# A change to a kernel

A Trainium2 kernel in raw Bass. Each change is traced through the code before it is run; then its result is given, and at the end why.

## The inputs

From the reference program:

~~~python
kernel_name = 'mk_cond_resid_d2_seqx_r2_36115d'
_drawn_inputs = setup_inputs
def setup_inputs(seed: int=0):
    np.random.seed(seed)
    _w = jnp.asarray
    def _rec_inputs():
        import jax
        import jax.numpy as jnp
        _rk = jax.random.key(seed)
        x = -7.109e-05 + 0.9999 * jax.random.normal(jax.random.fold_in(_rk, 1), (32, 128, 1024), jnp.float32)
        _lenS = 128 - jax.random.randint(jax.random.fold_in(_rk, 7), (32,), 0, max(1, 128 // 4) + 1, jnp.int32)
        _lenS2 = 128 - jax.random.randint(jax.random.fold_in(_rk, 8), (32,), 0, max(1, 128 // 4) + 1, jnp.int32)
        itok_B_1_198 = jax.random.randint(jax.random.fold_in(_rk, 11), (32,), 1, 199, jnp.int32)
        cond_1 = jax.random.uniform(jax.random.fold_in(_rk, 12), (32, 1), jnp.float32, 0.0, 1.37214)
        return (x, itok_B_1_198, cond_1)
    x, itok_B_1_198, cond_1 = _rec_inputs()
    def _L0_cond_setup():
        import jax, jax.numpy as jnp
        import numpy as np
        B, C, T = (128, 128, 1024)
        S, D = (200, 128)
        key = jax.random.key(seed)
        k1, k2, k3 = jax.random.split(key, 3)
        x = jax.random.normal(k1, (B, C, T), dtype=jnp.float32)
        conditions = jax.random.randint(k2, (B,), 0, S, dtype=jnp.int64)
        weights = jax.random.normal(k3, (S, C, D), dtype=jnp.float32) / jnp.sqrt(jnp.float32(C))
        return {'x': x, 'conditions': conditions, 'weights': weights}
    _L0_cond_all = _L0_cond_setup()
    _L0_cond_in = {k: v for k, v in _L0_cond_all.items() if k in ('weights',)}
    del _L0_cond_all
    def _L1_cond_setup():
        import jax, jax.numpy as jnp
        import numpy as np
        B, S, D_MODEL, NHEAD = (4, 1024, 1024, 16)
        HEAD_DIM = D_MODEL // NHEAD
        key = jax.random.key(seed)
        ks = jax.random.split(key, 6)
        scale = 1.0 / np.sqrt(D_MODEL)
        return {'hidden_states': jax.random.normal(ks[0], (B, S, D_MODEL), dtype=jnp.float32), 'attention_precision': jax.random.uniform(ks[1], (B, 1, 1), dtype=jnp.float32, minval=0.5, maxval=2.0), 'Wq': jax.random.normal(ks[2], (D_MODEL, D_MODEL), dtype=jnp.float32) * scale, 'Wk': jax.random.normal(ks[3], (D_MODEL, D_MODEL), dtype=jnp.float32) * scale, 'Wv': jax.random.normal(ks[4], (D_MODEL, D_MODEL), dtype=jnp.float32) * scale, 'Wo': jax.random.normal(ks[5], (D_MODEL, D_MODEL), dtype=jnp.float32) * scale}
    _L1_cond_all = _L1_cond_setup()
    _L1_cond_in = {k: v for k, v in _L1_cond_all.items() if k in ('Wq', 'Wk', 'Wv', 'Wo')}
    del _L1_cond_all
    return {'x': x, 'itok_B_1_198': itok_B_1_198, 'cond_1': cond_1, 'L0_cond_weights': _L0_cond_in['weights'], 'L1_cond_Wq': _L1_cond_in['Wq'], 'L1_cond_Wk': _L1_cond_in['Wk'], 'L1_cond_Wv': _L1_cond_in['Wv'], 'L1_cond_Wo': _L1_cond_in['Wo']}
def setup_inputs(seed=0):
    import zlib
    import numpy as np
    out = dict(_drawn_inputs(seed))
    spreads = {}
    factors = {}
    for name, (base, spread) in spreads.items():
        noise = np.random.default_rng([zlib.crc32(name.encode()), seed]).standard_normal(out[name].shape)
        drawn = base * np.exp(spread * noise) if base else spread * noise
        out[name] = jnp.asarray(drawn.astype(out[name].dtype))
    for name, factor in factors.items():
        out[name] = (out[name] * factor).astype(out[name].dtype)
    return out
~~~

## The kernel

This version passes the check below.

~~~python
from contextlib import ExitStack
import numpy as np
import concourse.bass as bass
from concourse import mybir
B, S, D, H, HD = 32, 128, 1024, 16, 64
GB = 4
NG = B // GB
T = GB * S
DC = D // 128
NC = 4
NW = 200
NEG = -3.0e38
def cond_attention(nc, x, idx, cond, w0, wq, wk, wv, wo, mask_d, ident_d, out):
    f32, f32r, i32 = mybir.dt.float32, mybir.dt.float32r, mybir.dt.int32
    ACT, ALU, AX = mybir.ActivationFunctionType, mybir.AluOpType, mybir.AxisListType.X
    pe, act, dve, pool, sp = nc.tensor, nc.scalar, nc.vector, nc.gpsimd, nc.sync
    x1_d = nc.dram_tensor("x1_scratch", [B, 128, D], f32).ap()
    xt_d = nc.dram_tensor("xt_scratch", [NG, 128, DC * T], f32).ap()
    at_d = nc.dram_tensor("at_scratch", [NG, 128, DC * T], f32).ap()
    ctx = ExitStack()
    with ctx:
        def sb(name, shape, dt=f32):
            return ctx.enter_context(nc.sbuf_tensor("t_" + name, shape, dt))
        def pb(name):
            return ctx.enter_context(nc.psum_tensor("p_" + name, [128, 512], f32))
        def sem(name):
            return ctx.enter_context(nc.semaphore(name))
        WH = [sb(f"WH{n}", [128, DC, 512], f32r) for n in range(3)]
        WL = [sb(f"WL{n}", [128, DC, 512], f32r) for n in range(3)]
        XH = sb("XH", [128, DC, T], f32r)
        XL = sb("XL", [128, DC, T], f32r)
        XS = sb("XS", [128, DC, T])
        VH = sb("VH", [128, GB, 512], f32r)
        VL = sb("VL", [128, GB, 512], f32r)
        QH = sb("QH", [128, T], f32r)
        QL = sb("QL", [128, T], f32r)
        KH = sb("KH", [128, GB, 256], f32r)
        KL = sb("KL", [128, GB, 256], f32r)
        xr = [sb(f"xr{n}", [128, D]) for n in range(2)]
        xh = sb("xh", [128, 512], f32r)
        xl = sb("xl", [128, 512], f32r)
        wr = [sb(f"wr{n}", [128, 128]) for n in range(2)]
        wh = sb("wh", [128, 128], f32r)
        wl = sb("wl", [128, 128], f32r)
        WR = [sb(f"WR{n}", [128, 512]) for n in range(3)]
        SS = [sb(f"SS{n}", [128, 2, 128]) for n in range(2)]
        PP = [sb(f"PP{n}", [128, 2, 128]) for n in range(4)]
        PTH = [sb(f"PTH{n}", [128, 2, 128], f32r) for n in range(2)]
        PTL = [sb(f"PTL{n}", [128, 2, 128], f32r) for n in range(2)]
        AT = [sb(f"AT{n}", [128, T]) for n in range(2)]
        mask = sb("mask", [128, 128])
        ident = sb("ident", [128, 128])
        beta = sb("beta", [128, B])
        ix = sb("ix", [1, B], i32)
        ix2 = sb("ix2", [1, B], i32)
        st = sb("st", [128, GB, 8])
        PJ = [pb("PJ0"), pb("PJ1")]
        SC = [pb("SC0"), pb("SC1")]
        PT = [pb("PT0"), pb("PT1")]
        PV = pb("PV")
        LP = pb("LP")
        class Count:
            def __init__(self, name):
                self.sem, self.n = sem(name), 0
            def done(self, ins, by=1):
                ins.then_inc(self.sem, by)
                self.n += by
                return (self.sem, self.n)
        c_pe, c_act, c_dve = Count("pe_done"), Count("act_done"), Count("dve_done")
        waited = {}
        def wait(eng, *marks):
            for m in marks:
                if m is None:
                    continue
                key = (id(eng), id(m[0]))
                if waited.get(key, 0) < m[1]:
                    waited[key] = m[1]
                    eng.wait_ge(m[0], m[1])
        def PE(ins):
            return c_pe.done(ins)
        def A(ins):
            return c_act.done(ins)
        def V(ins):
            return c_dve.done(ins)
        l_xs = Count("load_xs")
        l_x = [Count(f"load_x{n}") for n in range(2)]
        l_w = [Count(f"load_w{n}") for n in range(2)]
        l_xsb = [Count(f"load_xs_b{b}") for b in range(GB)]
        l_wr = [Count(f"load_wr{n}") for n in range(3)]
        l_c = [Count(f"load_c{n}") for n in range(4)]
        l_x1 = [Count(f"load_x1_{n}") for n in range(2)]
        s_xt = Count("store_xt")
        s_x1 = [Count(f"store_x1_{n}") for n in range(2)]
        s_at = [Count(f"store_at{n}") for n in range(2)]
        s_out = [Count(f"store_out{n}") for n in range(2)]
        def split(dst_h, dst_l, src, src_ready, dst_free, later=1):
            free = list(dst_free)
            wait(act, *src_ready, *free)
            ms = [A(act.activation(dst_h, src, ACT.Copy))]
            def low():
                wait(dve, *src_ready, *free, ms[0])
                ms.append(V(dve.tensor_tensor(dst_l, src, dst_h.bitcast(f32), ALU.subtract)))
            if later:
                at(place[0] + later, low)
            else:
                low()
            return ms
        m_mask = l_c[0].done(sp.dma_start(mask[:], mask_d), 16)
        m_ident = l_c[1].done(sp.dma_start(ident[:], ident_d), 16)
        m_ix = l_c[2].done(sp.dma_start(ix[:], idx), 16)
        m_b = l_c[3].done(sp.dma_start(beta[:], cond.to_broadcast([128, B])), 16)
        wait(dve, m_ix)
        m = V(dve.tensor_scalar(ix2[:], ix[:], 0, NW, ALU.is_lt, ALU.mult))
        wait(dve, m)
        m = V(dve.tensor_tensor(ix[:], ix[:], ix2[:], ALU.add))
        wait(dve, m)
        m_ix = V(dve.tensor_scalar(ix2[:], ix[:], 0, NW - 1, ALU.max, ALU.min))
        wait(dve, m_b)
        m_beta = V(dve.tensor_scalar(beta[:], beta[:], 4.0, None, ALU.min))
        m_kz = V(dve.memset(KH[:].bitcast(f32), 0.0))
        m_kz = V(dve.memset(KL[:].bitcast(f32), 0.0))
        free_wr = [[], [], []]
        w_ready = [[None] * DC for _ in range(3)]
        w_free = [[] for _ in range(3)]
        n_wr = [0]
        def load_weight(slot, src, half, d):
            n = n_wr[0] % 3
            n_wr[0] += 1
            wait(sp, *free_wr[n])
            loaded = l_wr[n].done(sp.dma_start(WR[n][:], src[d * 128:(d + 1) * 128, half * 512:(half + 1) * 512]), 16)
            def finish():
                ms = split(WH[slot][:, d, :], WL[slot][:, d, :], WR[n][:], [loaded], w_free[slot])
                free_wr[n] = ms
                w_ready[slot][d] = ms
            return finish
        todo = []
        place = [0]
        order = [0]
        def at(p, stage):
            order[0] += 1
            todo.append((max(p, place[0]), order[0], stage))
        def hook():
            place[0] += 1
            while True:
                ready = [t for t in todo if t[0] <= place[0]]
                if not ready:
                    return
                t = min(ready)
                todo.remove(t)
                t[2]()
        def weights_at(p, slot, src, half, every=2, lag=3):
            for d in range(DC):
                def start(d=d, p=p):
                    fin = load_weight(slot, src, half, d)
                    at(p + every * d + lag, fin)
                at(p + every * d, start)
        x_free, w0_free = [[], []], [[], []]
        h_free, wh_free, lp_free = [[]], [[]], [[]]
        xs_free = [[] for _ in range(GB)]
        xs_ready = [[] for _ in range(GB)]
        def layer0(g, b, load_p, p, offsets=(3, 4, 6, 8, 11)):
            bb, z = g * GB + b, b % 2
            xb, wb = xr[z], wr[z]
            box = {"x1": [None, None]}
            def load():
                wait(sp, *x_free[z])
                box["x"] = l_x[z].done(sp.dma_start(xb[:], x[bb]), 16)
                wait(sp, m_ix, *w0_free[z])
                r = sp.value_load(ix2[0:1, bb:bb + 1], min_val=0, max_val=NW - 1)
                box["w"] = l_w[z].done(sp.dma_start(wb[:], w0[bass.ds(r, 1), :, :].rearrange("o c d -> (o c) d")), 16)
            def split_w():
                box["ws"] = split(wh[:], wl[:], wb[:], [box["w"]], wh_free[0])
                w0_free[z] = box["ws"]
                split_x(0)
            def split_x(h):
                box["xs"] = split(xh[:], xl[:], xb[:, h * 512:(h + 1) * 512], [box["x"]], h_free[0])
            def half_a(h):
                c = slice(h * 512, (h + 1) * 512)
                wait(pe, *box["ws"], *box["xs"], *lp_free[0])
                pe.matmul(LP[:], wh[:], xh[:], start=True, stop=False)
                pe.matmul(LP[:], wh[:], xl[:], start=False, stop=False)
                mm = PE(pe.matmul(LP[:], wl[:], xh[:], start=False, stop=True))
                h_free[0] = [mm]
                wait(dve, mm)
                box["x1"][h] = V(dve.tensor_tensor(xb[:, c], LP[:], xb[:, c], ALU.add))
                lp_free[0] = [box["x1"][h]]
                if h == 1:
                    wh_free[0] = [mm]
                    wait(sp, *box["x1"])
                    box["st"] = s_x1[z].done(sp.dma_start(x1_d[bb], xb[:]), 16)
            def half_b(h):
                wait(pe, box["x1"][h], m_ident)
                for k in range(4):
                    t = h * 4 + k
                    mm = pe.transpose(LP[:, k * 128:(k + 1) * 128], xb[:, t * 128:(t + 1) * 128], ident[:])
                mm = PE(mm)
                wait(act, mm, *xs_free[b])
                ev = A(act.activation(XS[:, h * 4:h * 4 + 4, b * 128:(b + 1) * 128],
                                      LP[:].rearrange("p (k s) -> p k s", k=4), ACT.Copy))
                lp_free[0] = [ev]
                xs_ready[b].append(ev)
                if h == 1:
                    x_free[z] = [mm, box["st"]]
                    if b == GB - 1:
                        wait(sp, *[m for r in xs_ready for m in r])
                        st_xt.append(s_xt.done(sp.dma_start(xt_d[g], XS[:].rearrange("p d t -> p (d t)")), 16))
            at(load_p, load)
            at(p, split_w)
            at(p + offsets[0], lambda: half_a(0))
            at(p + offsets[1], lambda: split_x(1))
            at(p + offsets[2], lambda: half_b(0))
            at(p + offsets[3], lambda: half_a(1))
            at(p + offsets[4], lambda: half_b(1))
        st_xt = []
        x_ready = [[None] * GB for _ in range(DC)]
        def split_xt(d, free):
            ready = [m for r in xs_ready for m in r]
            ms = split(XH[:, d, :], XL[:, d, :], XS[:, d, :], ready, free)
            for b in range(GB):
                x_ready[d][b] = ms
            return ms
        def split_xt_batch(b, free, later=1):
            cols = slice(b * 128, (b + 1) * 128)
            ms = split(XH[:, :, cols], XL[:, :, cols], XS[:, :, cols], xs_ready[b], free, later)
            for d in range(DC):
                x_ready[d][b] = ms
            return ms
        def reload_xs(src, g, marks, extra=()):
            wait(sp, *marks, *extra)
            m = l_xs.done(sp.dma_start(XS[:].rearrange("p d t -> p (d t)"), src[g]), 16)
            for b in range(GB):
                xs_ready[b][:] = [m]
        nblk = [0]
        pj_free = [[], []]
        def block(lhs, rhs, ready):
            n = nblk[0] % 2
            nblk[0] += 1
            wait(pe, *pj_free[n])
            for d in range(DC):
                wait(pe, *ready(d))
                (lh, ll), (rh, rl) = lhs(d), rhs(d)
                pe.matmul(PJ[n][:], lh, rh, start=(d == 0), stop=False)
                pe.matmul(PJ[n][:], lh, rl, start=False, stop=False)
                mm = pe.matmul(PJ[n][:], ll, rh, start=False, stop=(d == DC - 1))
                if d == DC - 1:
                    mm = PE(mm)
                hook()
            return n, mm
        v_ready, v_free = [None] * GB, [[] for _ in range(GB)]
        q_ready, k_ready = [None], [None]
        q_free, k_free = [[]], [[]]
        def row_block(slot, b):
            cols = slice(b * 128, (b + 1) * 128)
            return block(lambda d: (XH[:, d, cols], XL[:, d, cols]),
                         lambda d: (WH[slot][:, d, :], WL[slot][:, d, :]),
                         lambda d: [*w_ready[slot][d], *x_ready[d][b]])
        def col_block(slot, c):
            cols = slice(c * 128, (c + 1) * 128)
            return block(lambda d: (WH[slot][:, d, cols], WL[slot][:, d, cols]),
                         lambda d: (XH[:, d, :], XL[:, d, :]),
                         lambda d: [*w_ready[slot][d], *[m for b in range(GB) for m in x_ready[d][b]]])
        def v_block(b, later):
            n, mm = row_block(2, b)
            w_free[2] = [mm]
            def empty():
                v_ready[b] = split(VH[:, b, :], VL[:, b, :], PJ[n][:], [mm], v_free[b])
                pj_free[n] = v_ready[b]
            if later:
                at(place[0] + later, empty)
            else:
                empty()
        def q_empty(g, n, mm):
            w_free[0] = [mm]
            wait(dve, mm, m_beta)
            pj = PJ[n][:].rearrange("p (b s) -> p b s", b=GB)
            sc = V(dve.tensor_tensor(pj, pj, beta[:, g * GB:(g + 1) * GB].unsqueeze(2).to_broadcast([128, GB, 128]), ALU.mult))
            q_ready[0] = split(QH[:], QL[:], PJ[n][:], [sc], q_free[0])
            pj_free[n] = q_ready[0]
        def k_empty(n, mm):
            w_free[1] = [mm]
            pj = PJ[n][:].rearrange("p (b s) -> p b s", b=GB)
            free = list(k_free[0])
            wait(act, mm, m_kz, *free)
            parts = [(slice(64 * h, 64 * h + 64), slice(128 * h, 128 * h + 128)) for h in range(2)]
            ms = [A(act.activation(KH[r, :, k], pj[r], ACT.Copy)) for r, k in parts]
            def low():
                wait(dve, mm, *free)
                for h, (r, k) in enumerate(parts):
                    wait(dve, ms[h])
                    ms.append(V(dve.tensor_tensor(KL[r, :, k], pj[r], KH[r, :, k].bitcast(f32), ALU.subtract)))
            at(place[0] + 1, low)
            k_ready[0] = ms
            pj_free[n] = ms
        def last_blocks(g, c):
            banks = [nblk[0] % 2, (nblk[0] + 1) % 2]
            nblk[0] += 2
            cols = slice(c * 128, (c + 1) * 128)
            def step(slot, d):
                n = banks[slot]
                if d == 0:
                    wait(pe, *pj_free[n])
                wait(pe, *w_ready[slot][d], *[m for b in range(GB) for m in x_ready[d][b]])
                lh, ll, rh, rl = WH[slot][:, d, cols], WL[slot][:, d, cols], XH[:, d, :], XL[:, d, :]
                pe.matmul(PJ[n][:], lh, rh, start=(d == 0), stop=False)
                pe.matmul(PJ[n][:], lh, rl, start=False, stop=False)
                mm = pe.matmul(PJ[n][:], ll, rh, start=False, stop=(d == DC - 1))
                if slot == 1:
                    mm = PE(mm)
                    split_xt(d, [mm])
                elif d == DC - 1:
                    mm = PE(mm)
                hook()
                return mm
            for i in range(DC + 2):
                if i < DC:
                    mm = step(0, i)
                    if i == DC - 1:
                        q_empty(g, banks[0], mm)
                if i >= 2:
                    mm = step(1, i - 2)
            k_empty(banks[1], mm)
        sc_free, pt_free = [[], []], [[], []]
        pv_free = [[]]
        ss_free, pp_free, pth_free = [[], []], [[] for _ in range(GB)], [[], []]
        at_free = [[], []]
        n_at = [0]
        at_done = [[] for _ in range(NG)]
        def attention(g, ph, c, p0, places=(0, 2, 4, 5), lags=(2, 4, 5, 8)):
            an = n_at[0] % 2
            n_at[0] += 1
            ev = []
            def unit(u):
                z, o = u % 2, (u % 2) * 256
                box = {}
                bank = SC[z]
                def scores():
                    cols = slice(u * 128, (u + 1) * 128)
                    wait(pe, *q_ready[0], *k_ready[0], *sc_free[z])
                    pe.matmul(bank[:, 0:256], QH[:, cols], KH[:, u, :], start=True, stop=False)
                    pe.matmul(bank[:, 0:256], QH[:, cols], KL[:, u, :], start=False, stop=False)
                    mm = PE(pe.matmul(bank[:, 0:256], QL[:, cols], KH[:, u, :], start=False, stop=True))
                    if u == GB - 1:
                        q_free[0], k_free[0] = [mm], [mm]
                    wait(dve, mm, m_mask, *ss_free[z])
                    ms = V(dve.scalar_tensor_tensor(
                        out=SS[z][:], in0=bank[:, 0:256].rearrange("p (h k) -> p h k", h=2), scalar=HD ** -0.5,
                        in1=mask[:].unsqueeze(1).to_broadcast([128, 2, 128]), op0=ALU.mult, op1=ALU.add))
                    sc_free[z] = [ms]
                    wait(dve, ms)
                    mx = V(dve.tensor_reduce(st[:, u, 0:2], SS[z][:], AX, ALU.max, negate=True))
                    box["mx"] = mx
                def exps():
                    wait(act, box["mx"], *pp_free[u])
                    for h in range(2):
                        me = A(act.activation(PP[u][:, h, :], SS[z][:, h, :], ACT.Exp, bias=st[:, u, h:h + 1],
                                              scale=1.0, accum_out=st[:, u, 2 + h:3 + h]))
                    ss_free[z] = [me]
                    box["e"] = me
                def norm():
                    wait(dve, box["e"])
                    m = V(dve.reciprocal(st[:, u, 4:6], st[:, u, 2:4]))
                    wait(dve, m)
                    box["n"] = V(dve.tensor_tensor(PP[u][:], PP[u][:],
                                                   st[:, u, 4:6].unsqueeze(2).to_broadcast([128, 2, 128]), ALU.mult))
                def turn():
                    wait(pe, box["n"], m_ident, *pt_free[z])
                    pe.transpose(PT[z][:, 0:128], PP[u][:, 0, :], ident[:])
                    mm = PE(pe.transpose(PT[z][:, 128:256], PP[u][:, 1, :], ident[:]))
                    pp_free[u] = [mm]
                    pt = PT[z][:, 0:256].rearrange("p (h k) -> p h k", h=2)
                    box["p"] = split(PTH[z][:], PTL[z][:], pt, [mm], pth_free[z])
                    pt_free[z] = box["p"]
                def values():
                    cc = slice(c * 128, (c + 1) * 128)
                    wait(pe, *box["p"], *v_ready[u], *pv_free[0])
                    out_ = PV[:, o:o + 256]
                    pe.matmul(out_, VH[:, u, cc], PTH[z][:].rearrange("p h k -> p (h k)"), start=True, stop=False)
                    pe.matmul(out_, VH[:, u, cc], PTL[z][:].rearrange("p h k -> p (h k)"), start=False, stop=False)
                    mm = PE(pe.matmul(out_, VL[:, u, cc], PTH[z][:].rearrange("p h k -> p (h k)"), start=False, stop=True))
                    pth_free[z] = [mm]
                    v_free[u] = [mm]
                    if u % 2:
                        pv = PV[:].rearrange("p (u h k) -> p u h k", u=2, h=2)
                        dst = AT[an][:].rearrange("p (b s) -> p b s", b=GB)[:, u - 1:u + 1, :]
                        wait(act, mm, *at_free[an])
                        e0 = A(act.activation(dst[0:64], pv[0:64, :, 0, :], ACT.Copy))
                        wait(dve, mm, *at_free[an])
                        e1 = V(dve.tensor_copy(dst[64:128], pv[64:128, :, 1, :]))
                        ev.extend([e0, e1])
                        pv_free[0] = [e0, e1]
                    if u == GB - 1:
                        wait(sp, *ev)
                        j = ph * NC + c
                        m = s_at[an].done(sp.dma_start(at_d[g][:, j * T:(j + 1) * T], AT[an][:]), 16)
                        at_free[an] = [m]
                        at_done[g].append(m)
                p = p0 + places[u]
                at(p, scores)
                at(p + lags[0], exps)
                at(p + lags[1], norm)
                at(p + lags[2], turn)
                at(p + lags[3], values)
            for u in range(GB):
                unit(u)
        FIRST = 8
        layer0(0, 0, 0, 1, offsets=(2, 3, 4, 6, 7))
        weights_at(1, 2, wv, 0, every=1, lag=1)
        for b in range(1, GB):
            layer0(0, b, 1 if b == 1 else 8 * b, FIRST + 8 * b - 8, offsets=(2, 3, 4, 6, 8))
        weights_at(FIRST + 4, 0, wq, 0)
        weights_at(FIRST + 21, 1, wk, 0)
        while place[0] < FIRST:
            hook()
        for ph in range(2):
            for g in range(NG):
                first, last = ph == 0 and g == 0, g == NG - 1
                base = place[0]
                xs_read = [m for d in range(DC) for m in (x_ready[d][0] or ())]
                if ph == 0 and not last:
                    if not first:
                        for b in range(GB):
                            xs_free[b] = xs_read + st_xt[-1:]
                            xs_ready[b][:] = []
                            layer0(g + 1, b, base + 2 + 18 * b, base + 8 + 18 * b)
                elif ph == 0:
                    reload_xs(xt_d, 0, xs_read, st_xt)
                elif not last:
                    reload_xs(xt_d, g + 1, xs_read)
                else:
                    reload_xs(at_d, 0, xs_read, at_done[0])
                for b in range(GB):
                    if first:
                        xs_free[b] = split_xt_batch(b, [], later=0)
                    v_block(b, 4 if b == 0 and not first else 0)
                if first:
                    for b in range(GB):
                        xs_free[b] = [*xs_free[b], *st_xt]
                        xs_ready[b][:] = []
                        layer0(1, b, place[0] + 1 + 12 * b, place[0] + 3 + 12 * b, offsets=(3, 4, 6, 8, 10))
                if last:
                    weights_at(place[0] + 2, 2, *((wv, 1) if ph == 0 else (wo, 0)))
                for c in range(NC - 1):
                    n, mm = col_block(0, c)
                    q_empty(g, n, mm)
                    n, mm = col_block(1, c)
                    k_empty(n, mm)
                    attention(g, ph, c, place[0] + 3)
                last_blocks(g, NC - 1)
                attention(g, ph, NC - 1, place[0] + 3)
                if last:
                    weights_at(place[0] + 2, 0, *((wq, 1) if ph == 0 else (wo, 1)))
                if last and ph == 0:
                    weights_at(place[0] + 18, 1, wk, 1)
        x1_free = [x_free[0], x_free[1]]
        o_free = [[], []]
        n_out = 0
        xs_read = [m for d in range(DC) for m in x_ready[d][0]]
        stored_x1 = [(c.sem, c.n) for c in s_x1]
        def xs_batch(g, b, marks):
            wait(sp, *marks, *at_done[g])
            cols = slice(b * 128, (b + 1) * 128)
            src = at_d[g].rearrange("p (d t) -> p d t", d=DC)[:, :, cols]
            xs_ready[b][:] = [l_xsb[b].done(sp.dma_start(XS[:, :, cols], src), 16)]
        for b in range(GB):
            xs_batch(1, b, xs_read)
        for g in range(NG):
            turns = [(b, h) for b in range(GB) for h in range(2)]
            if g == 0:
                turns.sort(key=lambda t: t[1])
            for b, half in turns:
                bb, slot = g * GB + b, (2, 0)[half]
                i = n_out % 2
                n_out += 1
                cols = slice(half * 512, (half + 1) * 512)
                wait(sp, *x1_free[i], *stored_x1)
                loaded = l_x1[i].done(sp.dma_start(xr[i][:, 0:512], x1_d[bb][:, cols]), 16)
                n, mm = row_block(slot, b)
                wait(dve, mm, loaded, *(o_free[i] or at_free[i]))
                ev = V(dve.tensor_tensor(AT[i][:], PJ[n][:], xr[i][:, 0:512], ALU.add))
                pj_free[n], x1_free[i] = [ev], [ev]
                wait(sp, ev)
                o_free[i] = [s_out[i].done(sp.dma_start(out[bb][:, cols], AT[i][:]), 16)]
                if half == 1 and g + 1 < NG:
                    ms = split_xt_batch(b, [mm])
                    if g + 2 < NG:
                        at(place[0] + 2, lambda g=g, b=b, ms=ms: xs_batch(g + 2, b, ms))
        for c in [*s_out, *s_at, *s_x1, s_xt]:
            wait(sp, (c.sem, c.n))
_OUT = ((B, S, D), "float32")
def kernel(x, itok_B_1_198, cond_1, L0_cond_weights, L1_cond_Wq, L1_cond_Wk, L1_cond_Wv, L1_cond_Wo):
    import concourse.bacc as bacc
    from concourse.bass_utils import run_bass_kernel_spmd
    f = np.float32
    rows = np.arange(128)
    arrays = {
        "x": np.ascontiguousarray(x),
        "idx": np.ascontiguousarray(itok_B_1_198).reshape(1, B),
        "cond": np.ascontiguousarray(cond_1).reshape(1, B),
        "w0": np.ascontiguousarray(L0_cond_weights),
        "wq": np.ascontiguousarray(np.asarray(L1_cond_Wq).T),
        "wk": np.ascontiguousarray(np.asarray(L1_cond_Wk).T),
        "wv": np.ascontiguousarray(np.asarray(L1_cond_Wv).T),
        "wo": np.ascontiguousarray(np.asarray(L1_cond_Wo).T),
        "mask": np.where(rows[None, :] <= rows[:, None], f(0), f(NEG)).astype(f),
        "ident": np.eye(128, dtype=f),
    }
    nc = bacc.Bacc("TRN2", target_bir_lowering=False, num_devices=1)
    args = [nc.dram_tensor(n, a.shape, mybir.dt.from_np(a.dtype), kind="ExternalInput").ap() for n, a in arrays.items()]
    out = nc.dram_tensor("out", _OUT[0], mybir.dt.from_np(np.dtype(_OUT[1])), kind="ExternalOutput").ap()
    cond_attention(nc, *args, out)
    r = run_bass_kernel_spmd(nc, [arrays], core_ids=[0])
    return r.results[0]["out"]
~~~

## The check

Each version is built for the chip and then run in the instruction-level simulator with its race detector on. The run must end, and the outputs must be finite and agree with the reference within bounds. A version can fail by a data race, a semaphore race, a deadlock, NaN or inf, wrong values, a read of memory that it has not written, or a refusal by the build. The simulator fills memory that was never written with NaN and refuses most reads of bytes that still belong to an earlier tile. The race detector takes semaphore waits and drains, with what follows from them, as order. Queue order serves between TensorE's matmuls and transposes, except in the row-tile case below; on another engine it does not order a compute instruction's write after an earlier compute instruction's read, whatever the distance. It also counts as data races, when nothing orders them, two engines on one PSUM bank and 32-partition quadrant, reads included; two matmuls from different row tiles of one tiling mode into one bank and quadrant; and two Pool instructions in which different Q7 cores both read or both write the same 16 partitions, the cores being counted from each operand's start partition. A wait on an engine's compute instruction covers its earlier compute instructions. Most reads of SBUF or PSUM bytes last written under another tensor's name are refused, padding included.

## Change 1, to the kernel above

~~~diff
--- before.py
+++ after.py
@@ -269,8 +269,10 @@
                 at(place[0] + later, empty)
             else:
                 empty()
-        def q_empty(g, n, mm):
+        def q_empty(g, n, mm, later=0):
             w_free[0] = [mm]
+            at(place[0] + later, lambda: q_empty_now(g, n, mm)) if later else q_empty_now(g, n, mm)
+        def q_empty_now(g, n, mm):
             wait(dve, mm, m_beta)
             pj = PJ[n][:].rearrange("p (b s) -> p b s", b=GB)
             sc = V(dve.tensor_tensor(pj, pj, beta[:, g * GB:(g + 1) * GB].unsqueeze(2).to_broadcast([128, GB, 128]), ALU.mult))
@@ -325,7 +327,7 @@
         at_free = [[], []]
         n_at = [0]
         at_done = [[] for _ in range(NG)]
-        def attention(g, ph, c, p0, places=(0, 2, 4, 5), lags=(2, 4, 5, 8)):
+        def attention(g, ph, c, p0, places=(0, 3, 6, 8), lags=(2, 4, 5, 8)):
             an = n_at[0] % 2
             n_at[0] += 1
             ev = []
@@ -384,8 +386,7 @@
                         dst = AT[an][:].rearrange("p (b s) -> p b s", b=GB)[:, u - 1:u + 1, :]
                         wait(act, mm, *at_free[an])
                         e0 = A(act.activation(dst[0:64], pv[0:64, :, 0, :], ACT.Copy))
-                        wait(dve, mm, *at_free[an])
-                        e1 = V(dve.tensor_copy(dst[64:128], pv[64:128, :, 1, :]))
+                        e1 = A(act.activation(dst[64:128], pv[64:128, :, 1, :], ACT.Copy))
                         ev.extend([e0, e1])
                         pv_free[0] = [e0, e1]
                     if u == GB - 1:
@@ -441,7 +442,7 @@
                     weights_at(place[0] + 2, 2, *((wv, 1) if ph == 0 else (wo, 0)))
                 for c in range(NC - 1):
                     n, mm = col_block(0, c)
-                    q_empty(g, n, mm)
+                    q_empty(g, n, mm, 4)
                     n, mm = col_block(1, c)
                     k_empty(n, mm)
                     attention(g, ph, c, place[0] + 3)
~~~

### Trace

1. The diff, in order.
- `q_empty` gains `later`; it sets `w_free[0]` at once and may put `q_empty_now` (scale in PJ, split into QH/QL) on the hook schedule.
- `attention` has `places` (0,3,6,8) instead of (0,2,4,5). This shifts SC, SS, PP, st, PT, PTH/PTL, PV, AT and the `at_d` store.
- In `values`, `e1` (PV partitions 64-127 to AT) moves from DVE to ACT, and its DVE wait is removed.
- For c = 0..2, `q_empty` is called with 4.

2. Deferred Q. Let P be `place[0]` after a K block. The next `col_block(0, c)` ends at P+8, so `q_empty_now` runs at P+12, inside the next K block. Could QH be rewritten before the last scores of the previous c are issued? Unit 3 scores run at P+3+8 = P+11 and set `q_free[0], k_free[0] = [mm], [mm]`. P+11 precedes P+12, so the split waits on it. In `last_blocks`, `step(0, 7)` ends at P+13, also later.

3. PJ bank of the deferred Q. The K block uses the other bank. Q's bank is next used by the block starting at P+16, after `pj_free[n] = q_ready[0]` at P+12; the low half is appended to the same list at P+13. The new scores start at P+19 and wait on both halves. Closed. Setting `w_free[0]` early is sound, because the Q matmuls are already issued.

4. Two-slot buffers under the new places. Scores run at P+3,6,9,11; exps at 5,8,11,13; turns at 8,11,14,16; values at 11,14,17,19. SS[0] is rewritten at 9 after exps at 5, SS[1] at 11 after exps at 8. PTH[0] is rewritten at 14 after values at 11, PTH[1] at 16 after values at 14. PV is drained at 14, before values at 17, through `pv_free[0]`. The next attention's values start at P+27. None overtakes its free mark.

5. VH at a group boundary. Let E be `place[0]` after `last_blocks`. VH[0] is emptied at E+12 and its values are at E+11. VH[1] is emptied at E+16 against values at E+14, VH[2] at E+24 against E+17, VH[3] at E+32 against E+19. `v_free` is current every time.

6. The copy on ACT. ScalarE may read PSUM and write SBUF, and both slices start at partition 64. `wait(act, mm, *at_free[an])` stands before `e0` on the same engine, so it covers `e1`. SP waits on `*ev` before the store, and PE waits on both through `pv_free`. The removed DVE wait belonged only to the removed DVE copy. Closed.

7. AT slots between attentions. Slot `an` follows c % 2, since four attentions run per group. The same slot returns 32 places later, and the store is issued at P+19, so `at_free` is set by then.

8. AT in the output loop. Does the last attention finish with its slot before `AT[i]` becomes an output buffer? The last attention is ph 1, g 7, c 3, so `an` = 1. With E as before, units 0 and 1 are copied into AT[1] at E+14; units 2 and 3, and the `at_d` store, are due at E+19. In the old version the latter were due at E+3+5+8 = E+16.
The output loop's first `row_block` ends at E+8 and uses AT[0], whose store for c = 2 was issued at E+3. The second ends at E+16 with i = 1. It then executes:
`wait(dve, mm, loaded, *(o_free[i] or at_free[i]))`
`ev = V(dve.tensor_tensor(AT[i][:], PJ[n][:], xr[i][:, 0:512], ALU.add))`
`o_free[1]` is empty and `at_free[1]` still holds the store of c = 1. Formerly the hook at E+16 had already issued the store of c = 3; now it is three hooks away.

9. Following it: SP waits for `ev` and reads all of AT[1] into `out[1][:, 0:512]`, with its mark in `o_free[1]`. At E+19, in the third row block, unit 3 runs `wait(act, mm, *at_free[an])`, again the c = 1 store, and ACT writes AT[1] columns 256-511. ACT never waits on `s_out[1]`. The output DMA's read and ACT's writes are therefore unordered. PE's `mm` cannot supply the order, since nothing on PE waits for that DMA. The Trainium skill's DMA page names the completion semaphore as the order an author has, and it is missing here.

10. The values suffer too. Columns 0-255 of AT[1] hold output rows when the c = 3 store sends them to `at_d[7]`, so batches 28 and 29 lose their attention result for that chunk. Those numbers are finite and wrong.

11. Deadlock check: every wait names a mark already issued when the wait is emitted, so no cycle arises. The readers of `at_d[7]` come later, through `xs_batch` for g + 2 = 7, after E+19.

12. Ranking: the unordered pair on AT[1] exists on every schedule, because no semaphore joins the output DMA to the late ACT copies. Wrong values follow from the same overlap, but the race comes first and the detector is on. The forecast is a data race in SBUF at the start of the output projection.

Verdict before the run: it fails with a data race (chance of passing: 3 in 100).

### Result

The version failed with a data race.

~~~text
RaceCondition: Single-core race (core 0)
WRITE(t_AT1) without proper synchronization with prior op READ(t_AT1) that updates store_out1 to 16, but this WRITE only waited on store_out1 >= 0. The prior op is SDMA packets on HWDGE queue of SP (qSPDynamicHW) engines 0,1,2,3,4,5,6,7,8,9,10,11,12,13,14,15 (#251 on engine 0).
Prior Instruction I-17106 :  SP DMACopy wait:S[dve_done]>=1961 out=[dt.float32@out_set+131072:[[1024, 128], [1, 512]]] in=[dt.float32@t_AT1_set:[[512, 128], [1, 512]]] queue=qSPDynamicHW mode=Copy oob_is_err=True cce_op=AluOpType.bypass single_packet=False ant_dge_precooked=True  update:S[store_out1]+=16
Current Instruction I-17136 : ACT Activation wait:S[pe_done]>=1202 out=[dt.float32@t_AT1_set+256:[[512, 64], [1, 256]]] in=[dt.float32@p_PV_set:[[512, 64], [256, 2], [1, 128]], 0, 1, 0] func=ActivationFunctionType.Copy  update:S[act_done]++1
~~~

## Trying a fix

Steps 8 and 9 found this: the output DMA I-17106 reads `t_AT1` for `out` batch 1 (offset 131072) under `store_out1`, while I-17136 is the late `e0` copy of `PV` into columns 256-511. The final attention must leave AT[1] before the second output block.

~~~diff
--- before.py
+++ after.py
@@ -448,5 +448,6 @@
                     attention(g, ph, c, place[0] + 3)
                 last_blocks(g, NC - 1)
-                attention(g, ph, NC - 1, place[0] + 3)
+                attention(g, ph, NC - 1, place[0] + 3,
+                          places=(0, 2, 4, 5) if last and ph == 1 else (0, 3, 6, 8))
                 if last:
                     weights_at(place[0] + 2, 0, *((wq, 1) if ph == 0 else (wo, 1)))
~~~

In the final attention unit 3 values and the `at_d[7]` store return to E+16, whose hook runs before the second output block touches AT[1]; `at_free[1]` then names that store. The c = 2 store at E+3 still precedes the use of AT[0] at E+8. At E+13 unit 1 values and unit 3 turn coincide, but registration order runs the values first. A fault hidden behind the first, in the deferred Q or the ACT copies, remains a small risk. Chance of passing: 93 in 100.

The patched version passed the check.

The run confirms that the fault is gone and that nothing shows behind it; the patched version was not run on a chip. The patch cures it without an added wait, giving up the wider `places` in one of 64 attentions. The cause's "must leave AT[1] before the second output block" is too strong: output sums in a buffer apart from `AT` would also remove the conflict.

## Why change 1 failed

The message's missing `store_out1` wait decides the case; the Trainium skill's DMA page likewise gives the completion semaphore as the order available to an author. Before the change, the last of the old `places` put the final `at_d` store inside the second output block's last hook, so `at_free[1]` was current when `AT[1]` was reused. A chip would be harmed (not run): `ev` overwrites columns 0-255 before their store to `at_d[7]`.

The trace in hindsight. The forecast was right, with the real cause. Step 8 decided it by comparing E+16 with E+19, and step 9 named the exact pair.

Step 7 is false in "The same slot returns 32 places later": that holds only within a group. From c = 2 to the next group's c = 0, or c = 3 to c = 1, it is 64, because 32 places of V blocks intervene.

The result settles the missing `store_out1` wait. The wrong values of step 10, for batches 28 and 29, follow from the code, but the run of the failing version reported only the race. The patched version does not have them, since its final `at_d[7]` store is issued before `AT[1]` takes an output sum.

To carry over. When a change delays scheduled stages, recount the last iteration against the code that follows the loop, and check that any free list read there, like `o_free[i] or at_free[i]`, has already been set by the buffer's final user.
